# A change to a kernel

A Trainium2 kernel in raw Bass. Each change is traced through the code before it is run; then its result is given, and at the end why.

## The inputs

From the reference program:

~~~python
kernel_name = 'mk_decoder_preln_d1_seqx_r8_259a26'
~~~

The reference program's inputs, by name, type and shape:

~~~text
x: float32 [32, 64, 256]
ctx_2048: float32 [32, 64, 256]
L0_attn_Wq: float32 [256, 256]
L0_attn_Wk: float32 [256, 256]
L0_attn_Wv: float32 [256, 256]
L0_attn_Wo: float32 [256, 256]
L0_xattn_Wq: float32 [256, 256]
L0_xattn_bq: float32 [256]
L0_xattn_Wkv: float32 [256, 512]
L0_xattn_bkv: float32 [512]
L0_xattn_Wp: float32 [256, 256]
L0_xattn_bp: float32 [256]
L0_ffn_gate: float32 [8, 256]
L0_ffn_expert_bias: float32 [8]
L0_ffn_w1: float32 [8, 128, 256]
L0_ffn_w2: float32 [8, 256, 128]
L0_ffn_w3: float32 [8, 128, 256]
L0_ffn_shared_w1: float32 [128, 256]
L0_ffn_shared_w2: float32 [256, 128]
L0_ffn_shared_w3: float32 [128, 256]
~~~

## The kernel

This version passes the check below. Parts that the changes do not touch are left out, as marked.

~~~python
from contextlib import ExitStack
import numpy as np
import concourse.bass as bass
from concourse import mybir
F32 = mybir.dt.float32
BF16 = mybir.dt.bfloat16
F16 = mybir.dt.float16
U16 = mybir.dt.uint16
ALU = mybir.AluOpType
ACT = mybir.ActivationFunctionType
AX = mybir.AxisListType
P = 128
D = 256
C = D // P
# ... lines 15 to 29 left out
LN255 = float(np.log(255.0))
# ... lines 31 to 33 left out
class Tile:
    def __init__(self, idx):
        self.idx, self.par = idx, idx % 2
# ... lines 37 to 40 left out
    def exists(self):
        return 0 <= self.idx < T
    def count(self, n, extra=0):
        return self.idx * n + extra
    def due(self, n, extra=0):
        return self.idx * n + extra if self.idx * n + extra > 0 else None
    def pairs(self, n, extra=0):
        return self.idx // 2 * n + extra
# ... lines 49 to 51 left out
def layer_kernel(nc, a):
    with ExitStack() as ctx:
        def sb(name, shape, dt=F32):
            return ctx.enter_context(nc.sbuf_tensor(name, shape, dt))
        def sem(name):
            return ctx.enter_context(nc.semaphore(name))
        ident = sb("ident", [P, P])
        ident_bf = sb("ident_bf", [P, P], BF16)
        ident_f16 = sb("ident_f16", [P, P], F16)
        rope_cos = sb("rope_cos", [P, HD])
        rope_sin = sb("rope_sin", [P, HD])
        ones_row = sb("ones_row", [1, P])
        minus_half = sb("minus_half", [P, 1])
        earlier = sb("earlier", [P, E, E])
        w_qkv = sb("w_qkv", [P, C, 3 * D])
        w_o = sb("w_o", [P, C, D])
        w_xq = sb("w_xq", [P, C, D])
        b_xq = sb("b_xq", [1, D])
        early = sb("early", [P, 4 * D])
        w_kv = early[:].rearrange("p (c n) -> p c n", c=C)
# ... lines 72 to 78 stand in the diff
        w_s3 = sb("w_s3", [P, C, F])
        w_s2 = sb("w_s2", [F, D])
        w_1 = sb("w_1", [P, E, C, F], BF16)
        w_3 = sb("w_3", [P, E, C, F], BF16)
        w_2 = sb("w_2", [F, E, D], BF16)
        v_max = sb("v_max", [P, C])
        v_scale = sb("v_scale", [P, C])
        v_inv = sb("v_inv", [P, C])
        k_max = sb("k_max", [P, 2 * H])
        k_scale = sb("k_scale", [P, 2 * H])
        k_inv = sb("k_inv", [P, 2 * H])
# ... lines 90 to 110 left out
        x_in = sb("x_in", [P, 2, D])
        x_one = sb("x_one", [P, 2, D])
        x_two = sb("x_two", [P, D])
# ... lines 114 to 134 left out
        ho_t = sb("ho_t", [P, C, P])
# ... lines 136 to 143 left out
        xo_t = sb("xo_t", [P, C, P])
# ... lines 145 to 160 left out
        bank = {n: ctx.enter_context(nc.psum_tensor(f"ps_{n}", [P, 512], F32)) for n in (5, 6, 7)}
        bank_bf = {n: bank[n][:, :].bitcast(BF16) for n in bank}
# ... lines 163 to 165 left out
        w_loaded = sem("w_loaded")
# ... lines 167 to 191 left out
        x_loaded = [sem(f"x_loaded{i}") for i in range(2)]
        ln_stat = [sem(f"ln_stat{i}") for i in range(3)]
        ln_scaled = [sem(f"ln_scaled{i}") for i in range(3)]
        ln_done = [sem(f"ln_done{i}") for i in range(3)]
        ln_turned = [sem(f"ln_turned{i}") for i in range(3)]
        ln_kept = [sem(f"ln_kept{i}") for i in range(3)]
        qkv_made = sem("qkv_made")
        qkv_kept = sem("qkv_kept")
        rope_done = sem("rope_done")
        multiplied = sem("multiplied")
        fold_done = sem("fold_done")
        reduced = sem("reduced")
        hs_shift = sem("hs_shift")
        hs_exped = sem("hs_exped")
        hs_summed = sem("hs_summed")
        ho_done = sem("ho_done")
        ho_turned = sem("ho_turned")
# ... lines 209 to 215 stand in the diff
        q_kept = sem("q_kept")
        rows_cleared = sem("rows_cleared")
        sum_inverted = sem("sum_inverted")
        sum_spread = sem("sum_spread")
        sum_turned = sem("sum_turned")
        xo_kept = sem("xo_kept")
        xo_done = sem("xo_done")
        xo_projected = sem("xo_projected")
        two_done = sem("two_done")
        gate_made = sem("gate_made")
        shared_made = sem("shared_made")
# ... lines 227 to 238 left out
        out_done = sem("out_done")
        stored = sem("stored")
        settled = sem("settled")
# ... lines 242 to 247 left out
        def _(sp):
            def load_x(t):
                if (due := (t + -1).due(1)) is not None:
                    sp.wait_ge(one_done, due)
                    sp.sem_inc(settled, 1)
                sp.dma_start(x_in[:, t.par, :], a["x"][bass.ds(t.idx, 1)].rearrange("o p d -> (o p) d")
                             ).then_inc(x_loaded[t.par], 16)
            load_x(Tile(0))
            for buf, name in ((ident, "ident"), (w_qkv, "w_qkv"), (rope_cos, "rope_cos"), (rope_sin, "rope_sin")):
# ... lines 257 to 261 left out
            for buf, name in ((w_o, "w_o"), (w_xq, "w_xq"), (b_xq, "b_xq"), (w_p, "w_p"),
                              (b_p, "b_p"), (w_gate, "w_gate"), (b_expert, "b_expert"),
                              (earlier, "earlier"), (w_s1, "w_s1"), (w_s3, "w_s3"),
                              (w_s2, "w_s2")):
                sp.dma_start(buf[:], a[name]).then_inc(w_loaded, 16)
# ... lines 267 to 271 left out
            def store(t):
                sp.wait_ge(out_done, t.count(1, 1))
                sp.sem_inc(settled, 1)
                sp.dma_start(a["out"][bass.ds(t.idx, 1)].rearrange("o p d -> (o p) d"), x_out[:]
                             ).then_inc(stored, 16)
            def body(t):
                for h in range(H):
# ... lines 279 to 282 left out
                    if t.exists():
                        sp.wait_ge(prob_ready, t.count(H, h + 1))
                        sp.sem_inc(settled, 1)
                        if (due := t.due(H, h - RING + 1)) is not None:
                            sp.wait_ge(pv_done, due)
                            sp.sem_inc(settled, 1)
# ... lines 289 to 297 left out
        def _(pool):
            pool.memset(ones_row[:], 1.0).then_inc(const_made, 1)
# ... lines 300 to 302 left out
            def ln_scale(kind, t):
                pool.wait_ge(ln_stat[kind], t.count(2, 2))
                pool.sem_inc(settled, 1)
                if (due := t.due(1)) is not None:
                    pool.wait_ge(ln_done[kind], due)
                    pool.sem_inc(settled, 1)
                pool.tensor_scalar(var_eps[:, kind:kind + 1], mean_var[:, kind, 1:2], EPS, None, ALU.add
                    ).then_inc(ln_scaled[kind], 1)
                pool.wait_ge(ln_scaled[kind], t.count(3, 1))
                pool.sem_inc(settled, 1)
                pool.tensor_tensor(rstd[:, kind:kind + 1], var_eps[:, kind:kind + 1], minus_half[:],
                                   ALU.pow).then_inc(ln_scaled[kind], 1)
                pool.wait_ge(ln_scaled[kind], t.count(3, 2))
                pool.sem_inc(settled, 1)
# ... lines 317 to 326 stand in the diff
                pool.tensor_tensor(hs[:], hs[:], over(hs_max[:], H), ALU.subtract).then_inc(hs_shift, 1)
            def norm_ho(t):
                pool.wait_ge(reduced, t.count(8, 8))
                pool.sem_inc(settled, 1)
                pool.wait_ge(hs_summed, t.count(2, 2))
                pool.sem_inc(settled, 1)
                if (due := t.due(1)) is not None:
                    pool.wait_ge(ho_turned, due)
                    pool.sem_inc(settled, 1)
                pool.tensor_tensor(ho_n[:], ho[:], over(hs_inv[:], HD), ALU.mult).then_inc(ho_done, 1)
            def spread_sums(t):
                pool.wait_ge(sum_inverted, t.count(1, 1))
                pool.sem_inc(settled, 1)
                if (due := t.due(1)) is not None:
                    pool.wait_ge(sum_turned, due)
                    pool.sem_inc(settled, 1)
# ... lines 343 to 346 left out
            def choose(t):
                pool.wait_ge(gate_scored, t.count(2, 2))
                pool.sem_inc(settled, 1)
                for i in range(2):
                    if (due := t.due(EG)) is not None:
                        pool.wait_ge(routed_done[i], due)
                        pool.sem_inc(settled, 1)
# ... lines 354 to 356 left out
                pool.tensor_tensor(biased, sig, b_expert[:], ALU.add).then_inc(gate_chain, 1)
                pool.wait_ge(gate_chain, t.count(11, 1))
                pool.sem_inc(settled, 1)
                pool.tensor_tensor(ahead[:], others, mine, ALU.subtract).then_inc(gate_chain, 1)
                pool.wait_ge(gate_chain, t.count(11, 2))
                pool.sem_inc(settled, 1)
# ... lines 363 to 365 left out
                pool.sem_inc(settled, 1)
                pool.tensor_tensor(ties[:], ties[:], earlier[:], ALU.mult).then_inc(gate_chain, 1)
                pool.wait_ge(gate_chain, t.count(11, 5))
                pool.sem_inc(settled, 1)
                pool.tensor_tensor(beats[:], beats[:], ties[:], ALU.add).then_inc(gate_chain, 1)
                pool.wait_ge(gate_chain, t.count(11, 6))
                pool.sem_inc(settled, 1)
                pool.tensor_tensor(ties[:, :, 0:4], beats[:, :, 0:4], beats[:, :, 4:8], ALU.add
                    ).then_inc(gate_chain, 1)
                pool.wait_ge(gate_chain, t.count(11, 7))
                pool.sem_inc(settled, 1)
                pool.tensor_tensor(ties[:, :, 4:6], ties[:, :, 0:2], ties[:, :, 2:4], ALU.add
                    ).then_inc(gate_chain, 1)
                pool.wait_ge(gate_chain, t.count(11, 8))
                pool.sem_inc(settled, 1)
                pool.tensor_tensor(rank, ties[:, :, 4], ties[:, :, 5], ALU.add).then_inc(gate_chain, 1)
                pool.wait_ge(gate_chain, t.count(11, 9))
                pool.sem_inc(settled, 1)
                pool.tensor_scalar(rank, rank, 2.0, None, ALU.is_lt).then_inc(gate_chain, 1)
                pool.wait_ge(gate_chain, t.count(11, 10))
                pool.sem_inc(settled, 1)
                pool.tensor_tensor(routed_gate[:], rank, sig, ALU.mult).then_inc(gate_chain, 1)
            def rope(t):
                pool.wait_ge(qkv_kept, t.count(2, 1))
                pool.sem_inc(settled, 1)
                if (due := t.due(8)) is not None:
                    pool.wait_ge(multiplied, due)
                    pool.sem_inc(settled, 1)
# ... lines 394 to 401 left out
                pool.sem_inc(settled, 1)
                pool.tensor_tensor(qk_rot[:], qk_rot[:], qk_sin[:], ALU.add).then_inc(rope_done, 1)
            def multiply(i, t, a_, b_):
                if (due := t.due(12, FOLDED[i - 2] - (12 if i < 2 else 0))) is not None:
                    pool.wait_ge(fold_done, due)
                    pool.sem_inc(settled, 1)
                pool.tensor_tensor(product[:, i % 2], a_, b_, ALU.mult).then_inc(multiplied, 1)
            def fold(i, t):
                r = i % 2
                pool.wait_ge(multiplied, t.count(8, i + 1))
                pool.sem_inc(settled, 1)
                if (due := t.due(8, i - 1)) is not None:
                    pool.wait_ge(reduced, due)
                    pool.sem_inc(settled, 1)
                pool.tensor_tensor(folded[:, r], product[:, r, :, :, 0:HD // 2], product[:, r, :, :, HD // 2:HD],
                                   ALU.add).then_inc(fold_done, 1)
            def fold_more(i, t):
                r = i % 2
                pool.wait_ge(fold_done, t.count(12, FOLDED[i]))
                pool.sem_inc(settled, 1)
                pool.tensor_tensor(folded[:, r, :, :, 0:HD // 4], folded[:, r, :, :, 0:HD // 4],
                                   folded[:, r, :, :, HD // 4:HD // 2], ALU.add).then_inc(fold_done, 1)
            def score_products(j, t):
                if j == 0:
                    pool.wait_ge(rope_done, t.count(4, 4))
                    pool.sem_inc(settled, 1)
# ... lines 428 to 431 left out
            def value_products(j, t):
                if j == 0:
                    pool.wait_ge(hs_exped, t.count(1, 1))
                    pool.sem_inc(settled, 1)
                    pool.wait_ge(qkv_kept, t.count(2, 2))
                    pool.sem_inc(settled, 1)
# ... lines 438 to 440 left out
            def body(t):
# ... lines 442 to 464 left out
                    fold_more(0, a)
                if n.exists():
                    ln_scale(1, n)
                if a.exists():
                    fold_more(1, a)
                    score_products(2, a)
                    score_products(3, a)
                if m.exists():
                    choose(m)
                if a.exists():
                    fold(2, a)
# ... lines 476 to 483 stand in the diff
                    value_products(1, a)
                    fold(G, a)
                    fold(G + 1, a)
            def all_scores(t):
                for j in range(0, G, 2):
                    score_products(j, t)
                    score_products(j + 1, t)
                    for i in (j, j + 1):
                        fold(i, t)
                    for i in (j, j + 1):
                        fold_more(i, t)
# ... lines 495 to 500 left out
            value_products(0, first)
            value_products(1, first)
            fold(G, first)
            fold(G + 1, first)
            ln_scale(0, second)
            value_products(2, first)
            value_products(3, first)
            fold(G + 2, first)
            fold(G + 3, first)
            norm_ho(first)
            pool.wait_ge(k_chain, 6 * (T // 2))
# ... lines 512 to 519 stand in the diff
            value_products(0, second)
            value_products(1, second)
            fold(G, second)
            fold(G + 1, second)
            over_tiles(body)
        @block.scalar
        def _(act):
            act.wait_ge(qkv_loaded, 16 * 4)
            act.copy(ident_bf[:], ident[:]).then_inc(ident_cast, 1)
            act.copy(ident_f16[:], ident[:]).then_inc(ident_cast, 1)
            def keep_keys(t):
                act.wait_ge(k_turned, t + 1)
                act.copy(keys[:, :, P * t:P * t + P], ps_pv[:, :].bitcast(BF16).rearrange("p (a q) -> p a q", a=H // 2)
                         ).then_inc(keys_ready, 1)
            def high_part_of_keys(u):
# ... lines 535 to 540 left out
                act.copy(k_parts[:, r, :, :, 0, :].rearrange("p a h d -> p (a h) d"), k_deq[:, r]
                         ).then_inc(k_high, 1)
            def middle_part_of_keys(u):
                r = u % 2
                act.wait_ge(k_rested, u + 1)
                act.copy(k_parts[:, r, :, :, 1, :].rearrange("p a h d -> p (a h) d"), k_rest[:, r]
# ... lines 547 to 555 left out
                if u < T // 2:
                    bias_values(u)
                if 2 <= u:
                    keep_keys(2 * (u - 2) + 1)
                if u < T // 2:
                    high_part_of_keys(u)
                if 1 <= u <= T // 2:
                    middle_part_of_keys(u - 1)
            def keep_values(w):
                act.wait_ge(v_turned, w + 1)
                act.copy(values[:, 4 * w:4 * w + 4, :, 0::2, :].rearrange("p a g j d -> p (a g) j d"),
                         ps_score[:, w // 2, w % 2, :].bitcast(F16).rearrange("p (g j d) -> p g j d", j=2, d=HD)
                         ).then_inc(values_ready, 1)
            def ln_apply(kind, x, t):
                act.wait_ge(ln_scaled[kind], t.count(3, 3))
                if (due := t.due(1)) is not None:
                    act.wait_ge(ln_turned[kind], due)
                act.activation(normed[:, kind, :], x, ACT.Identity, bias=shift[:, kind:kind + 1],
                               scale=rstd[:, kind:kind + 1]).then_inc(ln_done[kind], 1)
            def ln_keep(kind, t):
                act.wait_ge(ln_turned[kind], t.count(1, 1))
                if (due := t.due((2, 1, 1)[kind])) is not None:
                    act.wait_ge((qkv_made, xq_made, shared_made)[kind], due)
                act.copy(normed_t[:, kind].rearrange("p c q -> p (c q)"), bank[5][:, 0:D]).then_inc(ln_kept[kind], 1)
            def keep_qkv(i, t):
                act.wait_ge(qkv_made, t.count(2, i + 1))
                if i == 0:
                    if (due := t.due(4)) is not None:
                        act.wait_ge(rope_done, due)
                    act.copy(qk[:].rearrange("p h d -> p (h d)"), bank[6][:, :]).then_inc(qkv_kept, 1)
                else:
                    if (due := t.due(8)) is not None:
                        act.wait_ge(multiplied, due)
                    act.copy(v_tok[:].rearrange("p d h -> p h d"), heads(bank[7][:, 0:D])).then_inc(qkv_kept, 1)
# ... lines 590 to 596 left out
            def keep_ho(t):
                act.wait_ge(ho_turned, t.count(1, 1))
                if (due := t.due(1)) is not None:
                    act.wait_ge(ho_projected, due)
                act.copy(ho_t[:].rearrange("p c q -> p (c q)"), bank[5][:, 0:D]).then_inc(ho_kept, 1)
            def keep_queries(t):
# ... lines 603 to 607 left out
                for j in range(2):
                    rows = slice(P // 2 * j, P // 2 * j + P // 2)
                    act.copy(queries[rows, t.par, :, j, :], bank_bf[5][rows, :].rearrange("p (a q) -> p a q", q=P)
                             ).then_inc(q_kept, 1)
            def exp_head(h, t):
# ... lines 613 to 615 left out
                    act.wait_ge(prob_turned[s], due)
                if h == 2 and t.starts():
                    act.wait_ge(k_split, T // 2)
                if h == 0:
                    if (due := (t + -1).due(1)) is not None:
                        act.wait_ge(sum_inverted, due)
                act.activation(prob[:, s, :].bitcast(U16), score[:, s, :], ACT.Exp,
                               bias=exp_bias[:, s:s + 1], scale=-1.0,
                               accum_out=prob_sum[:, t.par, h:h + 1]).then_inc(prob_ready, 1)
            def keep_xo(t):
                act.wait_ge(pv_done, t.count(H, H))
# ... lines 627 to 632 stand in the diff
                    act.wait_ge(gate_scored, due)
                act.activation(gate_exp[:], bank[5][:, 0:E], ACT.Exp, scale=-1.0).then_inc(gate_exped, 1)
            def shared_tanhs(t):
                act.wait_ge(shared_made, t.count(1, 1))
                if (due := t.due(2)) is not None:
                    act.wait_ge(shared_chain, due)
                act.activation(shared_tanh[:], bank[7][:, 0:P], ACT.Tanh, scale=0.5).then_inc(shared_tanhed, 1)
            def route(i, t):
                act.wait_ge(gate_chain, t.count(11, 11))
                act.wait_ge(ln_done[2], t.count(1, 1))
                if (due := t.due(2)) is not None:
# ... lines 644 to 647 left out
            def keep_routed(i, t):
# ... lines 649 to 651 left out
                act.copy(routed_t[:, EG * i:EG * i + EG].rearrange("p e c q -> p (e c q)"), bank_bf[6 + i]
                         ).then_inc(routed_kept, 1)
            def hidden_tanh(i, t):
# ... lines 655 to 657 left out
                act.activation(tanh[:].rearrange("p e q -> p (e q)"), bank[(5, 7)[i]][:, :], ACT.Tanh, scale=0.5
                               ).then_inc(hidden_tanhed, 1)
            def body(t):
                a, n, m, o = t + 2, t + 1, t + -1, t + -2
                late = 2 if t.starts() else 0
                behind = late // 2
                for h in range(H):
# ... lines 665 to 667 left out
                        hidden_tanh(0, m)
                    if t.starts() and h == 2:
                        head_exp(n)
                    if a.exists():
                        if h == 1 + behind:
                            ln_apply(0, x_in[:, a.par, :], a)
                        if h == 2 + behind:
                            ln_keep(0, a)
                        if h == 4 + behind:
                            keep_qkv(0, a)
                        if h == 7:
# ... lines 679 to 686 stand in the diff
                        if h == 9:
                            ln_keep(2, m)
                        if h == 10:
                            gate_exponentials(m)
                    if n.exists():
                        if h == 10 + late:
                            ln_apply(1, x_one[:, n.par, :], n)
                        if h == 11 + late:
                            ln_keep(1, n)
                    if m.exists() and h == 12:
                        shared_tanhs(m)
# ... lines 698 to 701 left out
                    if n.exists() and h == 13 + late:
# ... lines 703 to 710 left out
            ln_apply(0, x_in[:, 0, :], first)
            ln_keep(0, first)
            keep_qkv(0, first)
            keep_qkv(1, first)
            act.wait_ge(kv_loaded, 16 * 3)
            for u in range(T // 2 + 2):
                if u == 4:
                    head_exp(first)
                if u == 7:
                    ln_apply(0, x_in[:, 1, :], second)
                if u == 8:
                    ln_keep(0, second)
                if u == 9:
                    keep_qkv(0, second)
# ... lines 725 to 730 stand in the diff
            keep_values(1)
            keep_values(2)
            keep_queries(first)
            keep_values(3)
            over_tiles(body)
        @block.vector
        def _(dve):
            def quantise_keys(u):
                r = u % 2
                kp = ps_score[:, 0, r, :].rearrange("p (h d) -> p h d", d=HD)
                dve.wait_ge(k_product, u + 1)
# ... lines 742 to 752 left out
                dve.tensor_scalar(k_int[:], k_int[:], MAGIC, MAGIC, ALU.add, ALU.subtract
# ... lines 754 to 785 left out
            def scale_values():
                dve.wait_ge(w_loaded, 16 * 11)
# ... lines 788 to 792 left out
                for c in range(C):
                    dve.tensor_scalar(v_t[:, c, :], v_t[:, c, :], v_inv[:, c:c + 1], MAGIC, ALU.mult, ALU.add
                                      ).then_inc(v_chain, 1)
            def round_values():
# ... lines 797 to 799 left out
                for c in range(C):
                    dve.tensor_scalar(w_p[:, c, :], w_p[:, c, :], v_scale[:, c:c + 1], 1.0 / UNIT, ALU.mult, ALU.mult
# ... lines 802 to 807 left out
            def ln_gather(kind, x, t):
                if (due := t.due(3)) is not None:
                    dve.wait_ge(ln_scaled[kind], due)
                dve.bn_stats(stats[:, kind, :], x).then_inc(ln_stat[kind], 1)
            def ln_combine(kind, t):
                dve.wait_ge(ln_stat[kind], t.count(2, 1))
                dve.sem_inc(settled, 1)
                dve.bn_aggr(mean_var[:, kind, :], stats[:, kind, :]).then_inc(ln_stat[kind], 1)
            def reduce_scores(j, t):
# ... lines 817 to 820 left out
                dve.tensor_reduce(hs[:, G * j:G * j + G, :], folded[:, j % 2, :, :, 0:HD // 4], AX.X, ALU.add).then_inc(reduced, 1)
# ... lines 822 to 824 left out
            def sum_scores(t):
                dve.wait_ge(hs_exped, t.count(1, 1))
                dve.tensor_reduce(hs_sum[:], hs_exp[:], AX.X, ALU.add).then_inc(hs_summed, 1)
            def invert_sums(t):
                dve.wait_ge(hs_summed, t.count(2, 1))
                if (due := t.due(1)) is not None:
                    dve.wait_ge(ho_done, due)
                dve.reciprocal(hs_inv[:], hs_sum[:]).then_inc(hs_summed, 1)
            def reduce_values(j, t):
                dve.wait_ge(fold_done, t.count(12, 2 * G + j + 1))
                if j == 0:
# ... lines 836 to 847 stand in the diff
                                  ).then_inc(q_chain, 1)
            def quantise_queries(t):
                dve.wait_ge(q_chain, t.count(6, 1))
                dve.tensor_scalar(q_scale[:], q_max[:], HD ** -0.5 / 127.0, FLOOR, ALU.mult, ALU.max).then_inc(q_chain, 1)
                dve.wait_ge(q_chain, t.count(6, 2))
                dve.reciprocal(q_inv[:], q_scale[:]).then_inc(q_chain, 1)
                if (due := (t + -1).due(2 * H)) is not None:
                    dve.wait_ge(score_kept, due)
                dve.tensor_scalar(q_neg[:, t.par, :], q_scale[:], -1.0, None, ALU.mult).then_inc(q_chain, 1)
                dve.wait_ge(q_chain, t.count(6, 4))
                dve.scalar_tensor_tensor(out=q_float[:], in0=heads(bank[6][:, 0:D]), scalar=HD ** -0.5,
# ... lines 859 to 862 left out
                dve.tensor_scalar(q_parts[:, :, 0:3, :], q_float[:].unsqueeze(2).to_broadcast([P, H, 3, HD]),
                                  MAGIC, MAGIC, ALU.add, ALU.subtract).then_inc(q_chain, 1)
            def keep_scores(h, t):
                s = h % RING
                for i in range(2):
# ... lines 868 to 876 left out
                    dve.tensor_scalar(score[:, s, HALF * i:HALF * i + HALF], ps_score[:, i].rearrange("p b k -> p (b k)"),
                                      q_neg[:, t.par, h:h + 1], None, ALU.mult, ALU.min,
                                      accum_out=low[:, s, i:i + 1]).then_inc(score_kept, 1)
            def bias(h, t):
# ... lines 881 to 884 left out
                dve.tensor_scalar(exp_bias[:, s:s + 1], low[:, s, 0:1], low[:, s, 1:2], LN255, ALU.min, ALU.add
                                  ).then_inc(bias_ready, 1)
            def cross_sum(t):
                dve.wait_ge(prob_ready, t.count(H, H))
                if (due := t.due(2)) is not None:
                    dve.wait_ge(sum_spread, due)
                dve.reciprocal(sum_inv[:], prob_sum[:, t.par, :]).then_inc(sum_inverted, 1)
            def cross_norm(t):
                dve.wait_ge(sum_turned, t.count(1, 1))
                dve.wait_ge(xo_kept, t.count(1, 1))
                if (due := t.due(1)) is not None:
# ... lines 896 to 909 stand in the diff
                    dve.wait_ge(gate_chain, due)
                dve.tensor_scalar(gate[:, 0, :], gate_exp[:], 1.0, None, ALU.add
                    ).then_inc(gate_scored, 1)
                dve.wait_ge(gate_scored, t.count(2, 1))
                dve.reciprocal(gate[:, 1, :], gate[:, 0, :]).then_inc(gate_scored, 1)
            def route_last(t):
                dve.wait_ge(gate_chain, t.count(11, 11))
                dve.wait_ge(ln_done[2], t.count(1, 1))
                if (due := t.due(2)) is not None:
                    dve.wait_ge(routed_turned, due)
                for e in range(EG, E):
                    dve.tensor_scalar(routed[:, e, :], normed[:, 2, :], routed_gate[:, e:e + 1], None, ALU.mult
                                      ).then_inc(routed_done[1], 1)
            def silu_mul(t, chain, n, at, out, th, first_, second):
                dve.scalar_tensor_tensor(out=th, in0=th, scalar=1.0, in1=first_, op0=ALU.add, op1=ALU.mult
# ... lines 925 to 928 left out
            def shared_hidden(t):
# ... lines 930 to 932 left out
                silu_mul(t, shared_chain, 2, 0, shared_h[:], shared_tanh[:], bank[7][:, 0:P],
                         bank[7][:, P:2 * P])
            def expert_hidden(i, t):
# ... lines 936 to 942 left out
                silu_mul(t, hidden_chain, 4, 2 * i, flat(expert_h[:, EG * i:EG * i + EG]), flat(tanh[:]),
                         bank[(5, 7)[i]][:, :], bank[(6, 5)[i]][:, :])
            def add_out(t):
# ... lines 946 to 948 left out
                dve.tensor_tensor(x_out[:], x_two[:], bank[6][:, 0:D], ALU.add).then_inc(out_done, 1)
            def loaded(t):
                dve.wait_ge(x_loaded[t.par], t.pairs(16, 16))
            def body(t):
                a, n, m, o = t + 2, t + 1, t + -1, t + -2
                late = 2 if t.starts() else 0
                for h in range(H):
                    if t.exists():
                        keep_scores(h, t)
                    if a.exists():
                        if h == 0:
                            loaded(a)
                            ln_gather(0, x_in[:, a.par, :], a)
                        if h in (10, 11):
                            reduce_scores(h - 10, a)
                        if h == 14:
                            reduce_scores(2, a)
                            reduce_scores(3, a)
# ... lines 967 to 974 stand in the diff
                        if h in (1, 2) and not t.starts():
# ... lines 976 to 983 stand in the diff
                        if h == 0:
                            reduce_scores(1, n)
                            cast_experts(2)
                        if h == 1:
                            reduce_scores(2, n)
                            reduce_scores(3, n)
                            largest_score(n)
                        if h == 3:
                            sum_scores(n)
                            invert_sums(n)
                        if 5 <= h < 9:
                            reduce_values(h - 5, n)
                    if a.exists() and h == 0:
                        ln_combine(0, a)
                    if o.exists():
                        if h < 2:
                            expert_hidden(h, o)
                        if h == 2:
                            add_out(o)
                    if m.exists():
# ... lines 1004 to 1011 stand in the diff
                            invert_sums(n)
# ... lines 1013 to 1020 stand in the diff
                        if h == 10:
                            gate_scores(m)
                        if h == 13:
                            shared_hidden(m)
                            if not t.exists():
                                route_last(m)
                    if n.exists() and h == 12 + late:
                        largest_query(n)
                        quantise_queries(n)
                    if a.exists():
                        if h == 14:
# ... lines 1032 to 1034 left out
            ln_gather(0, x_in[:, 0, :], first)
# ... lines 1036 to 1039 left out
            for u in range(T // 2 + 2):
# ... lines 1041 to 1049 left out
                if u == 4:
                    sum_scores(first)
                    invert_sums(first)
                if u == 5:
                    value_maxima(0)
                    loaded(second)
                    ln_gather(0, x_in[:, 1, :], second)
                    ln_combine(0, second)
                if 5 <= u < 9:
                    reduce_values(u - 5, first)
                if u == 6:
                    cast_experts(0)
# ... lines 1062 to 1070 stand in the diff
            largest_query(first)
            quantise_queries(first)
            reduce_scores(0, second)
            over_tiles(body)
        @block.tensor
        def _(pe):
            def product_chunks(out, lhs, rhs, start=True, stop=True):
                for c in range(C):
                    mm = pe.matmul(out, lhs[c], rhs[c], start=start and c == 0, stop=stop and c == C - 1)
                return mm
            def turn_two(out, src):
                for c in range(C):
                    mm = pe.transpose(out[:, P * c:P * c + P], src[:, P * c:P * c + P], ident[:])
                return mm
            pe.wait_ge(qkv_loaded, 16 * 4)
            def key_product(u):
                if 6 * (u - 1) - 2 > 0:
                    pe.wait_ge(k_chain, 6 * (u - 1) - 2)
                for i in range(2):
                    t = 2 * u + i
                    o = ps_score[:, 0, u % 2, D * i:D * i + D]
                    product_chunks(o, [cond_t[:, c, P * t:P * t + P] for c in range(C)],
                                   [w_kv[:, c, 0:D] for c in range(C)], stop=False)
                    mm = pe.matmul(o, ones_row[:], b_k[:], start=False, stop=True)
                mm.then_inc(k_product, 1)
            def value_product(u):
# ... lines 1097 to 1099 left out
                product_chunks(ps_score[:, 1, u % 2, :],
# ... lines 1101 to 1132 left out
            def ln_turn(kind, t):
                pe.wait_ge(ln_done[kind], t.count(1, 1))
                if kind == 1:
                    if (due := (t + -1).due(1)) is not None:
                        pe.wait_ge(gate_exped, due)
                turn_two(bank[5], normed[:, kind, :]).then_inc(ln_turned[kind], 1)
            def queries_or_keys(i, t):
                if (due := (t + -3).due(1)) is not None:
                    pe.wait_ge(out_done, due)
# ... lines 1142 to 1144 left out
                mm = product_chunks(bank[6][:, D * i:D * i + D], [normed_t[:, 0, c, :] for c in range(C)],
                                    [w_qkv[:, c, D * i:D * i + D] for c in range(C)])
                if i == 1:
                    mm.then_inc(qkv_made, 1)
            def own_values(c, t):
                mm = pe.matmul(bank[7][:, 0:D], normed_t[:, 0, c, :], w_qkv[:, c, 2 * D:3 * D], start=c == 0,
                               stop=c == C - 1)
                if c == C - 1:
                    mm.then_inc(qkv_made, 1)
            def ho_turn(t):
                pe.wait_ge(ho_done, t.count(1, 1))
                turn_two(bank[5], ho_n[:].rearrange("p h d -> p (h d)")).then_inc(ho_turned, 1)
            def ho_project(t):
# ... lines 1158 to 1165 stand in the diff
                    pe.wait_ge(two_done, due)
                product_chunks(bank[6][:, 0:D], [normed_t[:, 1, c, :] for c in range(C)],
                               [w_xq[:, c, :] for c in range(C)], stop=False)
                pe.matmul(bank[6][:, 0:D], ones_row[:], b_xq[:], start=False, stop=True).then_inc(xq_made, 1)
            def q_turn(t):
                pe.wait_ge(q_chain, t.count(6, 6))
                for j in range(H // 2):
                    mm = pe.transpose(bank_bf[5][:, P * j:P * j + P],
                                      q_parts[:, 2 * j:2 * j + 2].rearrange("p h a d -> p (h a d)"), ident_bf[:])
                mm.then_inc(q_turned, 1)
            def scores(h, i, t):
# ... lines 1177 to 1180 left out
                for b in range(2):
                    k0 = HALF * i + KEYS * b
                    mm = pe.matmul(ps_score[:, i, b, :], queries[:, t.par, h // 2, h % 2, :],
# ... lines 1184 to 1197 left out
                                       start=(i == 0 and first), stop=(i == T - 1 and last))
                        if i == T - 1:
                            mm.then_inc(pv_done, 1)
            def sum_turn(t):
                pe.wait_ge(sum_spread, t.count(2, 2))
                for c in range(C):
                    mm = pe.transpose(bank[5][:, P * c:P * c + P], sum_wide[:, P * c:P * c + P], ident[:])
                mm.then_inc(sum_turned, 1)
            def xo_project(t):
                pe.wait_ge(xo_done, t.count(1, 1))
                if (t + 3).exists():
# ... lines 1209 to 1216 stand in the diff
                    pe.wait_ge(ln_kept[2], t.count(1, 1))
                    product_chunks(bank[5][:, 0:E], xt, [w_gate[:, c, :] for c in range(C)]).then_inc(gate_made, 1)
                    if (t + 2).exists():
                        pe.wait_ge(one_done, (t + 2).count(1, 1))
                    product_chunks(bank[7][:, 0:P], [w_s1[:, c, :] for c in range(C)], xt)
                else:
                    product_chunks(bank[7][:, P:2 * P], [w_s3[:, c, :] for c in range(C)], xt).then_inc(shared_made, 1)
            def routed_turn(i, t):
                if (due := t.due(EG, EG)) is not None:
                    pe.wait_ge(routed_done[i], due)
                pe.wait_ge(two_done, t.count(1, 1))
# ... lines 1228 to 1235 left out
            def experts(i, j, t):
# ... lines 1237 to 1246 left out
                for e in range(EG):
                    mm = product_chunks(bank[b][:, P * e:P * e + P], [w[:, EG * i + e, c, :] for c in range(C)],
                                        [routed_t[:, EG * i + e, c, :] for c in range(C)])
                mm.then_inc(hidden_made, 1)
            def experts_out(t):
                pe.wait_ge(hidden_chain, t.count(4, 4))
                out = bank[6][:, 0:D]
# ... lines 1254 to 1257 left out
            def body(t):
                a, n, m, o = t + 2, t + 1, t + -1, t + -2
                late = 2 if t.starts() else 0
                behind = late // 2
                for h in range(H):
# ... lines 1263 to 1296 left out
                    if n.exists():
                        if h == 7 + late:
                            ho_turn(n)
                        if h == 8 + late:
# ... lines 1301 to 1306 left out
                    if n.exists():
                        if h == 11 + late:
                            ln_turn(1, n)
                        if h == 12 + late:
                            xq(n)
                        if h == 13 + late:
# ... lines 1313 to 1327 left out
            for u in range(T // 2 + 2):
# ... lines 1329 to 1333 left out
                if u == 8:
# ... lines 1335 to 1339 left out
                    pe.wait_ge(w_loaded, 16 * 11)
# ... lines 1341 to 1348 left out
def kernel(x, ctx_2048, L0_attn_Wq, L0_attn_Wk, L0_attn_Wv, L0_attn_Wo, L0_xattn_Wq, L0_xattn_bq,
           L0_xattn_Wkv, L0_xattn_bkv, L0_xattn_Wp, L0_xattn_bp, L0_ffn_gate, L0_ffn_expert_bias,
# ... lines 1351 to 1353 left out
    def chunked(w):
        return np.asarray(w).reshape(C, P, -1).transpose(1, 0, 2)
    def experts_in(w):
        return np.asarray(w).reshape(E, F, C, P).transpose(3, 0, 2, 1).reshape(P, E, C * F)
    turned = np.arange(D).reshape(C, 2, G, HD).transpose(0, 2, 1, 3).reshape(D)
    w_kv = np.asarray(L0_xattn_Wkv)
    b_kv = np.asarray(L0_xattn_bkv)
    pos = (np.arange(P) % SEQ).astype(np.float32)
    inv = (1.0 / np.float32(10000.0) ** (np.arange(0, HD, 2, dtype=np.float32) / HD)).astype(np.float32)
    ang = pos[:, None] * inv[None, :]
    cos = np.repeat(np.cos(ang), 2, axis=1).astype(np.float32)
    sin = np.stack([-np.sin(ang), np.sin(ang)], axis=2).reshape(P, HD).astype(np.float32)
    arrays = {
        "x": np.asarray(x).reshape(T, P, D),
        "cond_t": np.asarray(ctx_2048).reshape(T // 4, KEYS, C, P).transpose(0, 3, 2, 1),
        "w_qkv": chunked(np.concatenate([np.asarray(w).T for w in (L0_attn_Wq, L0_attn_Wk, L0_attn_Wv)], axis=1)),
        "w_o": chunked(np.asarray(L0_attn_Wo).T),
        "w_xq": chunked(L0_xattn_Wq),
        "b_xq": np.asarray(L0_xattn_bq).reshape(1, D),
        "w_kv": chunked(np.concatenate([w_kv[:, :D], w_kv[:, D:][:, turned]], axis=1)),
# ... lines 1374 to 1380 stand in the diff
        "w_3": experts_in(L0_ffn_w3),
        "w_2": np.asarray(L0_ffn_w2).transpose(2, 0, 1),
        "w_s1": chunked(np.asarray(L0_ffn_shared_w1).T),
        "w_s3": chunked(np.asarray(L0_ffn_shared_w3).T),
        "w_s2": np.asarray(L0_ffn_shared_w2).T,
        "rope_cos": cos,
        "rope_sin": sin,
        "ident": np.eye(P, dtype=np.float32),
        "earlier": np.broadcast_to(np.tril(np.ones((E, E), np.float32), -1), (P, E, E)),
    }
    arrays = {n: np.ascontiguousarray(v) for n, v in arrays.items()}
    nc = bacc.Bacc("TRN2", target_bir_lowering=False, num_devices=1)
    aps = {n: nc.dram_tensor(f"in_{n}", v.shape, F32, kind="ExternalInput").ap() for n, v in arrays.items()}
    aps["out"] = nc.dram_tensor("out_0", (T, P, D), F32, kind="ExternalOutput").ap()
    layer_kernel(nc, aps)
    r = run_bass_kernel_spmd(nc, [{f"in_{n}": v for n, v in arrays.items()}], core_ids=[0])
    return r.results[0]["out_0"].reshape(32, SEQ, D)
~~~

## The check

Each version is built for the chip and then run in the instruction-level simulator with its race detector on. The run must end, and the outputs must be finite and agree with the reference within bounds. A version can fail by a data race, a semaphore race, a deadlock, NaN or inf, wrong values, a read of memory that it has not written, or a refusal by the build. The simulator fills memory that was never written with NaN and refuses most reads of bytes that still belong to an earlier tile.

## Change 1, to the kernel above

~~~diff
--- before.py
+++ after.py
@@ -72,7 +72,7 @@
         b_k = sb("b_k", [1, D])
         b_v = sb("b_v", [P, C])
         w_p = sb("w_p", [P, C, D])
-        b_p = sb("b_p", [P, D])
+        b_p = sb("b_p", [1, D])
         w_gate = sb("w_gate", [P, C, E])
         b_expert = sb("b_expert", [P, E])
         w_s1 = sb("w_s1", [P, C, F])
@@ -209,7 +209,6 @@
         ho_kept = sem("ho_kept")
         ho_projected = sem("ho_projected")
         one_done = sem("one_done")
-        bias_added = sem("bias_added")
         xq_made = sem("xq_made")
         q_chain = sem("q_chain")
         q_turned = sem("q_turned")
@@ -317,10 +316,6 @@
                 pool.tensor_scalar(shift[:, kind:kind + 1], mean_var[:, kind, 0:1],
                                    rstd[:, kind:kind + 1], -1.0, ALU.mult, ALU.mult
                     ).then_inc(ln_scaled[kind], 1)
-            def add_bias(t):
-                pool.wait_ge(ln_done[1], t.count(1, 1))
-                pool.sem_inc(settled, 1)
-                pool.tensor_tensor(x_one[:, t.par, :], x_one[:, t.par, :], b_p[:], ALU.add).then_inc(bias_added, 1)
             def shift_scores(t):
                 pool.wait_ge(hs_shift, t.count(2, 1))
                 pool.sem_inc(settled, 1)
@@ -476,8 +471,6 @@
                     fold(3, a)
                     fold_more(2, a)
                     fold_more(3, a)
-                if n.exists():
-                    add_bias(n)
                 if a.exists():
                     shift_scores(a)
                     value_products(0, a)
@@ -512,8 +505,6 @@
             pool.memset(queries[:].rearrange("p r a j q -> p (r a j q)").bitcast(F32), 0.0).then_inc(rows_cleared, 1)
             rope(second)
             ln_scale(1, first)
-            pool.wait_ge(w_loaded, 16 * 11)
-            add_bias(first)
             all_scores(second)
             shift_scores(second)
             ln_scale(0, Tile(2))
@@ -627,6 +618,16 @@
                 if (due := t.due(1)) is not None:
                     act.wait_ge(xo_done, due)
                 act.copy(xo_raw[:].rearrange("p c q -> p (c q)"), ps_pv[:, 0:D]).then_inc(xo_kept, 1)
+            def keep_one(t):
+                act.wait_ge(ln_stat[1], t.count(2, 1))
+                if (due := (t + -1).due(1)) is not None:
+                    act.wait_ge(xo_projected, due)
+                act.copy(x_one[:, t.par, :], bank[7][:, 0:D]).then_inc(one_done, 1)
+            def keep_two(t):
+                act.wait_ge(ln_stat[2], t.count(2, 1))
+                if (due := t.due(1)) is not None:
+                    act.wait_ge(out_done, due)
+                act.copy(x_two[:], bank[6][:, 0:D]).then_inc(two_done, 1)
             def gate_exponentials(t):
                 act.wait_ge(gate_made, t.count(1, 1))
                 if (due := t.due(2)) is not None:
@@ -679,8 +680,12 @@
                             keep_qkv(1, a)
                     if m.exists() and h == 2:
                         keep_xo(m)
+                    if m.exists() and h == 6:
+                        keep_two(m)
                     if n.exists() and h == 7 + late:
                         keep_ho(n)
+                    if n.exists() and h == 8 + late:
+                        keep_one(n)
                     if m.exists():
                         if h == 8:
                             ln_apply(2, x_two[:], m)
@@ -725,6 +730,7 @@
                     keep_ho(first)
                     keep_qkv(1, second)
                 keys_and_values(u)
+            keep_one(first)
             ln_apply(1, x_one[:, 0, :], first)
             ln_keep(1, first)
             keep_values(0)
@@ -836,12 +842,6 @@
                     if (due := t.due(1)) is not None:
                         dve.wait_ge(ho_done, due)
                 dve.tensor_reduce(ho[:, G * j:G * j + G, :], folded[:, j % 2], AX.X, ALU.add).then_inc(reduced, 1)
-            def add_one(t):
-                dve.wait_ge(ho_projected, t.count(1, 1))
-                dve.wait_ge(x_loaded[t.par], t.pairs(16, 16))
-                if (due := (t + -1).due(1)) is not None:
-                    dve.wait_ge(two_done, due)
-                dve.tensor_tensor(x_one[:, t.par, :], x_in[:, t.par, :], bank[7][:, 0:D], ALU.add).then_inc(one_done, 1)
             def largest_query(t):
                 dve.wait_ge(xq_made, t.count(1, 1))
                 dve.tensor_reduce(q_max[:], heads(bank[6][:, 0:D]), AX.X, ALU.max, apply_absolute_value=True
@@ -896,14 +896,6 @@
                     dve.wait_ge(xo_projected, due)
                 dve.tensor_tensor(xo_t[:].rearrange("p c q -> p (c q)"), bank[5][:, 0:D],
                                   xo_raw[:].rearrange("p c q -> p (c q)"), ALU.mult).then_inc(xo_done, 1)
-            def add_two(t):
-                dve.wait_ge(xo_projected, t.count(1, 1))
-                dve.wait_ge(bias_added, t.count(1, 1))
-                if (due := t.due(1)) is not None:
-                    dve.wait_ge(out_done, due)
-                if (due := t.due(1)) is not None:
-                    dve.wait_ge(ln_done[2], due)
-                dve.tensor_tensor(x_two[:], x_one[:, t.par, :], bank[6][:, 0:D], ALU.add).then_inc(two_done, 1)
             def gate_scores(t):
                 dve.wait_ge(gate_exped, t.count(1, 1))
                 if (due := t.due(11)) is not None:
@@ -967,8 +959,6 @@
                     if m.exists():
                         if h == (3 if t.exists() else 1):
                             cross_sum(m)
-                        if h == 6:
-                            add_two(m)
                     if n.exists():
                         if h == 0 and not t.starts():
                             sum_scores(n)
@@ -976,8 +966,6 @@
                             reduce_values(h - 1, n)
                         if h == 4 and not t.starts():
                             reduce_values(3, n)
-                        if h == 8 + late:
-                            add_one(n)
                     if t.exists():
                         bias(h, t)
                     if t.starts():
@@ -1004,8 +992,8 @@
                         if h == 5:
                             cross_norm(m)
                         if h == 6:
-                            dve.wait_ge(two_done, m.count(1, 1))
-                            ln_gather(2, x_two[:], m)
+                            dve.wait_ge(xo_projected, m.count(1, 1))
+                            ln_gather(2, bank[6][:, 0:D], m)
                             ln_combine(2, m)
                     if n.exists() and not t.starts():
                         if h == 0:
@@ -1013,8 +1001,8 @@
                         if h == 3:
                             reduce_values(2, n)
                     if n.exists() and h == 8 + late:
-                        dve.wait_ge(one_done, n.count(1, 1))
-                        ln_gather(1, x_one[:, n.par, :], n)
+                        dve.wait_ge(ho_projected, n.count(1, 1))
+                        ln_gather(1, bank[7][:, 0:D], n)
                     if n.exists() and h == 8 + late:
                         ln_combine(1, n)
                     if m.exists():
@@ -1062,9 +1050,8 @@
                 if u == 8:
                     value_maxima(1)
             scale_values()
-            add_one(first)
-            dve.wait_ge(one_done, 1)
-            ln_gather(1, x_one[:, 0, :], first)
+            dve.wait_ge(ho_projected, 1)
+            ln_gather(1, bank[7][:, 0:D], first)
             ln_combine(1, first)
             round_values()
             cast_experts(1)
@@ -1158,8 +1145,10 @@
                 pe.wait_ge(ho_kept, t.count(1, 1))
                 if (t + 1).exists():
                     pe.wait_ge(qkv_kept, (t + 1).count(2, 2))
-                product_chunks(bank[7][:, 0:D], [ho_t[:, c, :] for c in range(C)], [w_o[:, c, :] for c in range(C)]
-                               ).then_inc(ho_projected, 1)
+                pe.wait_ge(x_loaded[t.par], t.pairs(16, 16))
+                product_chunks(bank[7][:, 0:D], [ho_t[:, c, :] for c in range(C)], [w_o[:, c, :] for c in range(C)],
+                               stop=False)
+                pe.matmul(bank[7][:, 0:D], ident[:], x_in[:, t.par, :], start=False, stop=True).then_inc(ho_projected, 1)
             def xq(t):
                 pe.wait_ge(ln_kept[1], t.count(1, 1))
                 if (due := (t + -1).due(1)) is not None:
@@ -1209,8 +1198,11 @@
                     pe.wait_ge(qkv_kept, (t + 3).count(2, 1))
                 if (due := t.due(1)) is not None:
                     pe.wait_ge(out_done, due)
-                product_chunks(bank[6][:, 0:D], [xo_t[:, c, :] for c in range(C)], [w_p[:, c, :] for c in range(C)]
-                               ).then_inc(xo_projected, 1)
+                pe.wait_ge(one_done, t.count(1, 1))
+                out = bank[6][:, 0:D]
+                product_chunks(out, [xo_t[:, c, :] for c in range(C)], [w_p[:, c, :] for c in range(C)], stop=False)
+                pe.matmul(out, ident[:], x_one[:, t.par, :], start=False, stop=False)
+                pe.matmul(out, ones_row[:], b_p[:], start=False, stop=True).then_inc(xo_projected, 1)
             def gate_and_shared(i, t):
                 xt = [normed_t[:, 2, c, :] for c in range(C)]
                 if i == 0:
@@ -1374,7 +1366,7 @@
         "b_k": b_kv[:D].reshape(1, D),
         "b_v": b_kv[D:][turned].reshape(C, P).T,
         "w_p": chunked(np.asarray(L0_xattn_Wp)[turned]),
-        "b_p": np.broadcast_to(np.asarray(L0_xattn_bp).reshape(1, D), (P, D)),
+        "b_p": np.asarray(L0_xattn_bp).reshape(1, D),
         "w_gate": chunked(np.asarray(L0_ffn_gate).T),
         "b_expert": np.broadcast_to(np.asarray(L0_ffn_expert_bias).reshape(1, E), (P, E)),
         "w_1": experts_in(L0_ffn_w1),
~~~

### Trace

1. Hunks, in the diff's order.
- `b_p` shrinks from [P, D] to [1, D].
- Semaphore `bias_added` goes.
- Pool `add_bias` goes, with its body call, its prologue call and the pool's `w_loaded` wait beside it.
- ACT gains `keep_one` (bank 7 to `x_one`, increments `one_done`) and `keep_two` (bank 6 to `x_two`, increments `two_done`).
- ACT body calls them at h == 8 + late and h == 6; the ACT prologue calls `keep_one(first)`.
- DVE `add_one` and `add_two` go, with their calls.
- DVE `ln_gather` for kinds 2 and 1 reads banks 6 and 7, after `xo_projected` and `ho_projected`.
- PE `ho_project` adds `ident` x `x_in` into bank 7, after an `x_loaded` wait.
- PE `xo_project` waits on `one_done` and adds `ident` x `x_one` and `ones_row` x `b_p` into bank 6.
- The host array `b_p` becomes [1, D].

2. Shapes and arithmetic. `pe.matmul(out, ones_row[:], b_p[:], ...)` has K = 1, M = 128, N = 256, the same form as the existing `b_xq` matmul. `ident` as stationary [P, P] with `x_in[:, t.par, :]` [P, 256] gives x itself. Both outputs occupy 256 fp32 columns, 1 KiB of one 2 KiB bank. The flags start at c == 0 and stop on the appended matmul, so the group is one accumulation. `w_p` is already scaled by `v_scale` and 1/UNIT in `round_values`, so adding an unscaled residual and bias is consistent. The old bias went into `x_one` only after `ln_done[1]`; the new one enters bank 6 only. The values agree.

3. Does PE have the operands before they are read? `ident` is covered by `pe.wait_ge(qkv_loaded, 16 * 4)`. `b_p` is one of the eleven `w_loaded` loads, and PE waits `w_loaded, 16 * 11` in its prologue, ahead of the body. `ones_row` is already used by `key_product`. `x_in` has its own wait: tile 0 needs 16 on `x_loaded[0]`, tile 1 needs 16 on `x_loaded[1]`, tile 2 needs 32 on `x_loaded[0]`. The loads are there.

4. Can `load_x` overwrite `x_in` under the PE read? `load_x(t)` waits `(t + -1).due(1)` on `one_done`; for tile 2 that is 1, so tile 0 must have passed `keep_one`. That follows `ln_stat[1]`, which follows `ho_projected`, carried by the very matmul that reads `x_in`. For tile 3 it is 2, with the same chain for tile 1. Closed.

5. PSUM neighbours. In bank 7 the DVE `bn_stats` read increments `ln_stat[1]`, and ACT waits `t.count(2, 1)`: 1 for tile 0, 3 for tile 1, 2T-1 for the last. So the two reads of one bank, which the Trainium skill's PSUM page counts as a collision between engines, are ordered. The following `bn_aggr` touches SBUF only. `gate_and_shared` still waits `one_done` before writing bank 7. Bank 6 mirrors this with `ln_stat[2]`, and `xq` and `routed_turn` still wait `two_done`.

6. Does `x_one` get overwritten too early? `keep_one(t)` waits `xo_projected >= t - 1`: tile 2 waits for 1, so PE's read of tile 0's half is complete. The old ACT read in `ln_apply(1)` of tile 0 lies before that through `ln_done[1]`, `ln_turned[1]` and the query chain. For `x_two`, `keep_two(1)` waits `out_done >= 1`, after `add_out` and, through the expert chain, after `ln_apply(2)`. Closed.

7. Can the moved waits stall? In the prologue ACT waits `ln_stat[1] >= 1`, which DVE gives after `scale_values` and `ho_projected`; `keep_ho(first)` is already issued in the ACT loop above it. In the body, `keep_two(m)` at h == 6 needs DVE's h == 6 gather, which sits where `add_two`'s wait chain was. `out_done` for it comes from `add_out(o)` at h == 2. `xo_project` needs `one_done` of its tile, given an iteration earlier. No cycle appears in the printed lines; several PE body lines are left out.

8. Who orders the reads of the new ACT writes? Readers of `x_one`: PE in `xo_project`, which waits `one_done`, and ACT in `ln_apply(1, x_one[...])`. Readers of `x_two`: DVE `add_out`, whose waits are left out, and ACT in `ln_apply(2, x_two[:], m)`. The ACT reads need a look.

9. Prologue, tile 0. ACT issues `act.copy(x_one[:, t.par, :], bank[7][:, 0:D]).then_inc(one_done, 1)`, then directly `ln_apply(1, x_one[:, 0, :], first)`. The waits in `ln_apply` are `act.wait_ge(ln_scaled[kind], t.count(3, 3))`, that is 3, and an `ln_turned` wait that tile 0 skips. `ln_scaled[1]` comes from Pool `ln_scale`, which waits `ln_stat[1] >= 2`, which comes from `bn_aggr` on statistics of bank 7. Does any link follow the copy's completion? Before the change it did: DVE waited `one_done` before `ln_gather`, so `ln_scaled` implied `x_one` written. The gather now waits `ho_projected` instead. The whole chain can finish while the copy is in flight.

10. Does ACT's own queue suffice? The queue is strict FIFO, but that is issue order. The Trainium skill's VectorE page warns that a same-engine read-after-write is not safe without a semaphore, reports stale tails on VectorE and a stale ScalarE accumulator result, and says AWS's compiler also treats it as needing a semaphore. It gives no exemption for an ACT copy followed by an activation. The kernel follows that discipline: ACT `route` waits `ln_done[2]`, ACT's own increment, before using `normed`; DVE `ln_combine` waits its own `ln_stat`. There is no `act.wait_ge(one_done, ...)` between the copy and `ln_apply`.

11. Steady trip, t = 5. ACT writes `x_one` for n = 6 at h == 8 and reads it at h == 10. Between them are exponentials, `ln_apply(2)`, `ln_keep(2)` and `gate_exponentials(m)`. The last waits `gate_made`, which PE increments before it waits `one_done` for tile 6 but after it waits `ln_kept[2]`, an ACT increment that comes after the copy, so it does cover the copy. `shared_made` does follow that wait, but ACT meets it only at h == 12. For `x_two`, the write is at h == 6 and the read at h == 8, and `ln_scaled[2]` again derives from bank 6 alone. In neither does `ln_scaled` follow the write; some ACT lines in between are left out.

12. Weighing. Shapes, PSUM order, buffer reuse and stalls close. The unordered ACT pair on `x_one` in the prologue is met first: a write and a read of the same SBUF bytes with no semaphore between them, on every schedule. The pair on `x_two` follows later. The forecast is a data race on `x_one`. What remains for a pass is that the detector might accept in-order ACT execution, which the kernel's own self-waits speak against.

Verdict before the run: it fails with a data race (chance of passing: 12 in 100).

### Result

The version failed with a data race.

~~~text
RaceCondition: Single-core race (core 0)
READ(x_one) without proper synchronization with prior op WRITE(x_one) which is Activation instruction #53, but this READ is only synchronized with Activation instructions through #51.
Prior Instruction I-4365 : ACT TensorCopy wait:S[ln_stat1]>=1 out=[dt.float32@x_one_set:[[512, 128], [1, 256]]] in=[dt.float32@ps_7_set:[[512, 128], [1, 256]]]  update:S[one_done]++1
Current Instruction I-4367 : ACT Activation wait:S[ln_scaled1]>=3 out=[dt.float32@normed_set+256:[[768, 128], [1, 256]]] in=[dt.float32@x_one_set:[[512, 128], [1, 256]], dt.float32@shift_set+1:[[3, 128], [1, 1]], dt.float32@rstd_set+1:[[3, 128], [1, 1]], 0] func=ActivationFunctionType.Identity  update:S[ln_done1]++1
~~~

## Trying a fix

Steps 9 and 10 found this: I-4367, `ln_apply(1)` on `ln_scaled1>=3`, reads `x_one` synchronized only through Activation #51, while I-4365, the copy incrementing `one_done`, is #53. Step 11 covers `x_two`. `ln_apply`, shared by every call, must wait on ACT's own `one_done` or `two_done`.

~~~diff
--- before.py
+++ after.py
@@ -560,4 +560,6 @@
             def ln_apply(kind, x, t):
                 act.wait_ge(ln_scaled[kind], t.count(3, 3))
+                if kind > 0:
+                    act.wait_ge((one_done, two_done)[kind - 1], t.count(1, 1))
                 if (due := t.due(1)) is not None:
                     act.wait_ge(ln_turned[kind], due)
~~~

Each activation of kind 1 or 2 now follows completion of the copy it reads. The count is t + 1, and that copy always stands earlier on ACT, so the wait adds no cycle. The next increment of either semaphore comes later on ACT, after the wait. The remaining risk is a second fault hidden by the first, likely in left-out waits around banks 6 and 7 or in `add_out`, but the printed reuse chains close. Chance of passing: 82 in 100.

The patched version passed the check.

The passing run confirms that the pair on `x_one` is ordered and that no second fault showed in the simulator; the patched version was not run on a chip. The patch cures the fault and keeps all of change 1. It gives up only the start of an activation before its copy completes. The wait could also stand at each call of kind 1 or 2. The `two_done` half was not tested alone. The forecast's doubt about banks 6 and 7 and `add_out` was a guess at left-out lines.

## Why change 1 failed

The deciding rule comes from the message and the Trainium skill's VectorE page: issue order on ScalarE or VectorE does not order a write before a read of the same bytes.

Before the change, DVE waited on `one_done` and `two_done` before gathering from `x_one` and `x_two`, so `ln_scaled` implied both writes.

Chip: unclear. That page measures stale same-engine reads on VectorE and, for ScalarE, an accumulator output used as the next op's `scale`. An ACT copy followed by an activation that waits on another semaphore was not run.

The trace in hindsight. The forecast was right, by the real cause. Steps 9 and 10 decided it, and they hold. The result settles the doubt in step 12 about a detector accepting in-order ACT execution. One detail of step 7 is false: `keep_one(n)` serves tile t + 1, while `xo_project` follows `cross_norm(m)` for tile t - 1, so a tile's `one_done` is given two iterations earlier, not one; the added slack leaves that step's conclusion standing. Step 6's order for overwriting `x_two`, step 7's absence of a cycle and step 11's steady trip rested partly on left-out lines; the passing run supports the first two in the simulator. The second suspected pair, `x_two` between `keep_two` and `ln_apply(2, ...)`, was not reached by the failing run; the patched version orders it through `two_done`.

To carry over. When a producer moves onto the engine that also consumes the buffer, and a statistics read moves off that buffer, check that some wait before the consumer's read still follows the completion of the new write, either on the write's own semaphore or through a chain that includes it, or that an explicit drain stands between the two: the old chain may now bypass the write.
